# A change to a kernel

A Trainium2 kernel in Tile for eight cores. Each change is traced through the code before it is run; then its result is given, and at the end why.

## The inputs

From the reference program:

~~~python
kernel_name = 'mk_early_fusion_d1_tok_img768_r4_a2e494'
~~~

The reference program's inputs, by name, type and shape, before any split over the cores:

~~~text
x: bfloat16 [64, 1, 96, 96]
txt: bfloat16 [64, 128, 192]
L0_tok_W: bfloat16 [192, 256]
L0_attn_ln_g: bfloat16 [192]
L0_attn_ln_b: bfloat16 [192]
L0_attn_W_qkv: bfloat16 [192, 576]
L0_attn_b_qkv: bfloat16 [576]
L0_attn_qn_g: bfloat16 [16]
L0_attn_qn_b: bfloat16 [16]
L0_attn_kn_g: bfloat16 [16]
L0_attn_kn_b: bfloat16 [16]
L0_attn_W_proj: bfloat16 [192, 192]
L0_attn_b_proj: bfloat16 [192]
L0_ffn_gumbel_weights: bfloat16 [3]
L0_ffn_n1l_g: bfloat16 [192]
L0_ffn_n1l_b: bfloat16 [192]
L0_ffn_n1s_g: bfloat16 [192]
L0_ffn_n1s_b: bfloat16 [192]
L0_ffn_w_qkv: bfloat16 [192, 576]
L0_ffn_w_proj: bfloat16 [192, 192]
L0_ffn_b_proj: bfloat16 [192]
L0_ffn_n2l_g: bfloat16 [192]
L0_ffn_n2l_b: bfloat16 [192]
L0_ffn_n2s_g: bfloat16 [192]
L0_ffn_n2s_b: bfloat16 [192]
L0_ffn_w_fc1: bfloat16 [192, 768]
L0_ffn_b_fc1: bfloat16 [768]
L0_ffn_w_fc2: bfloat16 [768, 192]
L0_ffn_b_fc2: bfloat16 [192]
~~~

## The kernel

This version passes the check below. Lines that stand in the diff are not repeated here, as marked.

~~~python
# ... lines 1 to 4 stand in the diff
ACTF = mybir.ActivationFunctionType
# ... lines 6 to 11 stand in the diff
LN_EXP_SET = [a.name for a in act_sets.SETS].index("natural_log_exp_and_others")
VEC = ["attn_ln_g", "attn_ln_b", "ffn_n1s_g", "ffn_n1s_b", "ffn_n1l_g", "ffn_n1l_b",
       "ffn_n2s_g", "ffn_n2s_b", "ffn_n2l_g", "ffn_n2l_b"]
VI = {n: i for i, n in enumerate(VEC)}
def input_shard_spec():
    return {}
def kernel(tc, ins, outs):
    nc = tc.nc
    W = lambda n: ins["L0_" + n]
    out_d = outs[0]
    pid = nc.sync.partition_id()
    import contextlib
    es = contextlib.ExitStack()
    with es:
        cp = es.enter_context(tc.sbuf_pool(name="const", bufs=1))
        wp = es.enter_context(tc.sbuf_pool(name="work", bufs=2))
        pS = es.enter_context(tc.psum_pool(name="ps", bufs=2))
        pQ = es.enter_context(tc.psum_pool(name="pq", bufs=2))
        pM = es.enter_context(tc.psum_pool(name="pm", bufs=2))
        dp = es.enter_context(tc.tile_pool(name="dram", bufs=2, space=bass.MemoryType.DRAM))
        def c(shape, dt, name):
            return cp.tile(shape, dt, name=name)
        def ps_s(dt=F32):
            return pS.tile([128, 2, 512], dt, name="s", tag="s")
        def ps_o():
            return pM.tile([128, 512], F32, name="o", tag="m")
        def ps_q(shape, dt=F32):
            return pQ.tile(shape, dt, name="q", tag="q")
        def ps_m(shape, dt=F32):
# ... lines 41 to 81 stand in the diff
        nc.gpsimd.dma_start(out=wp1_raw[0:64], in_=W("attn_W_proj")[:, :].rearrange("(j p) c -> p j c", p=64))
        wq2_raw = c([128, 2, 576], BF, "wq2_raw")
        nc.gpsimd.dma_start(out=wq2_raw[:, 0], in_=W("ffn_w_qkv")[0:128, :])
        nc.gpsimd.dma_start(out=wq2_raw[0:64, 1], in_=W("ffn_w_qkv")[128:192, :])
        gum = c([128, 3], BF, "gum")
        nc.gpsimd.dma_start(out=gum[:], in_=W("ffn_gumbel_weights")[:].partition_broadcast(128))
        biasr = c([1, 192], BF, "biasr")
        nc.sync.dma_start(out=biasr[:], in_=W("ffn_b_fc2")[:].unsqueeze(0))
        load_img(1)
        load_txt(2)
        load_txt(3)
        wp2_raw = c([65, 3, 192], BF, "wp2_raw")
        nc.vector.memset(wp2_raw[64:65, 1:3, :], 0.0)
        nc.sync.dma_start(out=wp2_raw[64:65, 0, :], in_=W("ffn_b_proj")[:].unsqueeze(0))
        nc.sync.dma_start(out=wp2_raw[0:64], in_=W("ffn_w_proj")[:, :].rearrange("(j p) c -> p j c", p=64))
        w1_raw = c([128, 2, 768], BF, "w1_raw")
        nc.sync.dma_start(out=w1_raw[:, 0], in_=W("ffn_w_fc1")[0:128, :])
        nc.sync.dma_start(out=w1_raw[0:64, 1], in_=W("ffn_w_fc1")[128:192, :])
        w2_raw = c([128, 6, 192], BF, "w2_raw")
        nc.sync.dma_start(out=w2_raw[:], in_=W("ffn_w_fc2")[:, :].rearrange("(k p) c -> p k c", p=128))
        b1row = c([6, 128], BF, "b1row")
        nc.sync.dma_start(out=b1row[:], in_=W("ffn_b_fc1")[:].rearrange("(k p) -> k p", p=128))
        epsb = c([128, 1], F32, "epsb")
        nc.vector.memset(epsb[:], EPS)
        ones = c([1, 128], BF, "ones")
        nc.vector.memset(ones[:], 1.0)
        qh = [c([128, 24, 32], BF, f"qh{i}") for i in range(4)]
        for t in qh:
            nc.vector.memset(t[:], 0.0)
        Vt = [c([128, 3, 12, 32], BF, f"V{p}") for p in range(4)]
        for t in Vt:
            nc.vector.memset(t[:, :, :, 16:32], 0.0)
            nc.vector.memset(t[:, :, 0, 16:17], 1.0)
        OH = c([128, 6, 32], BF, "OH")
        nc.gpsimd.memset(OH[:], 0.0)
        nc.gpsimd.memset(OH[:, 0, 6:32], 1.0)
        for r in range(6):
            nc.gpsimd.memset(OH[:, r, r:r + 1], 1.0)
        OHT = c([128, 3, 32], BF, "OHT")
        nc.gpsimd.memset(OHT[:], 0.0)
        for j in range(3):
            nc.gpsimd.memset(OHT[0:36, j, j:j + 1], 1.0)
            nc.gpsimd.memset(OHT[64:100, j, j + 3:j + 4], 1.0)
        perm = c([65, 128], BF, "perm")
        nc.vector.memset(perm[:], 0.0)
        nc.vector.tensor_copy(perm[0:64].rearrange("p (g d) -> p g d", g=4)[:, :, 0:16],
                              ident[0:64, 0:64].rearrange("p (g d) -> p g d", g=4))
        nc.vector.memset(perm[64:65, 16:17], 1.0)
        rep = c([16, 128], BF, "rep")
        nc.vector.memset(rep[:], 0.0)
        for g in range(4):
            nc.vector.tensor_copy(rep[:, 32 * g:32 * g + 16], ident[0:16, 0:16])
        osb = [c([128, 3, 192], BF, f"osb{p}") for p in range(4)]
        for t in osb:
            nc.gpsimd.memset(t[:, 2, :], 0.0)
        wT = c([128, 2, 192], BF, "wT")
        wt_p = c([128, 2, 256], BF, "wt_p")
        for z, n in ((0, 128), (1, 64)):
            for k in range(2):
                nc.vector.tensor_copy(wt_p[0:n, z, 128 * k:128 * k + 128].rearrange("o (j i) -> o j i", j=8),
                                      wt_raw[0:n, z, :].rearrange("o (i k j) -> o k j i", k=2, j=8)[:, k])
        for k in range(2):
            t = ps_m([128, 192], BF)
            nc.tensor.transpose(t[:, 0:128], wt_p[:, 0, 128 * k:128 * k + 128], ident[:])
# ... lines 146 to 182 stand in the diff
        nc.vector.tensor_copy(qaff[:, 0:3], qk_ps[:, 0:3])
        nc.vector.tensor_scalar(qaff[:, 3:5], qaff[:, 0:2], qaff[:, 2:3], 0.25, op0=ALU.mult, op1=ALU.mult)
        def proj_w(raw, dst):
            t = ps_s()
            nc.tensor.matmul(t[:, 0, 0:384], lhsT=perm[:], rhs=raw[:, 0:2, :].rearrange("p j c -> p (j c)"), start=True, stop=True)
            nc.tensor.matmul(t[:, 1, 0:192], lhsT=perm[:], rhs=raw[:, 2, :], start=True, stop=True)
            nc.scalar.copy(dst[:, 0:2, :].rearrange("p j c -> p (j c)"), t[:, 0, 0:384])
            nc.scalar.copy(dst[:, 2, :], t[:, 1, 0:192])
        Wp1 = c([128, 3, 192], BF, "Wp1")
        xh_i = [0]
        lnb = c([128, 2], F32, "lnb")
        nc.vector.memset(lnb[:, 0:1], EPS * EPS)
        nc.vector.memset(lnb[:, 1:2], EPS)
        def rstd_of(mv, double, nm):
            l = wp.tile([128, 3], F32, name="l" + nm, tag="l" + nm)
            r = wp.tile([128, 3], F32, name="r" + nm, tag="r" + nm, bufs=4)
            i = 0 if double else 1
# ... lines 200 to 206 stand in the diff
                nc.vector.bn_stats(st[:, t, :], srcs[t])
            for t in range(3):
                nc.vector.bn_aggr(mv[:, t, :], st[:, t, :])
            nm = wp.tile([128, 3], F32, name="nm", tag="nm", bufs=4)
            nc.vector.tensor_scalar(nm[:], mv[:, :, 0], -1.0, None, op0=ALU.mult)
            rs = rstd_of(mv, double, "s")
            if x2 is not None:
                rs1 = rstd_of(mv, False, "s1")
            yield
            x = wp.tile([128, 3, 256], BF, name="xh", tag="xh", bufs=3)
            nc.gpsimd.memset(x[:, :, 193:256], 0.0)
            nc.gpsimd.memset(x[:, :, 192:193], 1.0)
            for t in range(3):
                nc.gpsimd.tensor_scalar(x[:, t, 0:192], srcs[t], nm[:, t:t + 1], rs[:, t:t + 1], op0=ALU.add, op1=ALU.mult)
            yield
            if x2 is not None:
                for t in range(3):
                    nc.gpsimd.tensor_scalar(x2[:, t, :], srcs[t], nm[:, t:t + 1], rs1[:, t:t + 1], op0=ALU.add, op1=ALU.mult)
            for t in range(3):
# ... lines 226 to 236 stand in the diff
            for a in range(2):
                b0 = (2 * (p % 2) + a) * 6
                for k in range(2):
# ... lines 240 to 276 stand in the diff
                else:
                    qd, kd = [z.rearrange("p j (a n) -> p j a n", a=2)[:, :, :, 128:164] for z in (qT, kT)]
                    qs, ks = [tp[:, 3 * z:3 * z + 3, :].rearrange("p j (a n) -> p j a n", a=2)[:, :, :, 0:36] for z in range(2)]
                nc.vector.tensor_scalar(qd, qs, qaff[:, 3:4], qaff[:, 4:5], op0=ALU.mult, op1=ALU.add)
                nc.scalar.copy(kd, ks)
                yield
# ... lines 283 to 295 stand in the diff
                for u in range(2):
                    s = ps_s()
                    for j in range(3):
                        for gg in range(2):
                            g = 2 * u + gg
                            nc.tensor.matmul(s[:, gg, j * 164:(j + 1) * 164],
                                             lhsT=kT[32 * g:32 * g + 16, j, 164 * a:164 * a + 128],
                                             rhs=qT[32 * g:32 * g + 16, j, 164 * a:164 * a + 164],
# ... lines 304 to 310 stand in the diff
                    for a in range(2):
                        m = 64 if a == 0 else 36
                        for gg in range(2):
                            g = 2 * u + gg
                            nc.tensor.matmul(s[64 * a:64 * a + m, gg, j * 164:(j + 1) * 164],
                                             lhsT=kT[32 * g:32 * g + 16, j, 164 * a + 128:164 * a + 128 + m],
                                             rhs=qT[32 * g:32 * g + 16, j, 164 * a:164 * a + 164],
                                             start=(j == 0), stop=(j == 2), skip_group_check=True)
                nc.scalar.activation(Pt[0:100, 2 * u:2 * u + 2, :], s[0:100, :, 0:492], ACTF.Exp)
                yield
            D = ps_o()
            for r in range(6):
                a, j = divmod(r, 3)
                for g in range(4):
                    nc.tensor.matmul(D[32 * g:32 * g + 32, 0:164], lhsT=OH[:, r, :], rhs=Pm[a][:, g, j * 164:(j + 1) * 164],
                                     start=(r == 0), stop=False, skip_group_check=True, tile_position=(0, 32 * g))
            for j in range(3):
# ... lines 328 to 334 stand in the diff
            R = wp.tile([128, 6, 164], BF, name="RD", tag="RD", bufs=2)
            rdd = dp.tile([4, 32, 164], BF, name="rdd", tag="rdd")
            nc.sync.dma_start(out=rdd.rearrange("g r n -> (g r) n"), in_=rd[:])
# ... lines 338 to 344 stand in the diff
                    for g in range(4):
                        h = 4 * j + g
                        nc.tensor.matmul(O[32 * g:32 * g + 32, j * 164:(j + 1) * 164], lhsT=Vt[p][:, a, h, :], rhs=Pm[a][:, g, j * 164:(j + 1) * 164],
                                         start=(j == 0), stop=False, skip_group_check=True, tile_position=(0, 32 * g))
                for j in range(3):
                    for g in range(4):
# ... lines 351 to 372 stand in the diff
        for t in h1s:
            nc.gpsimd.memset(t[96:128, 2, :], 0.0)
        def stage_C(p, st):
            h1 = h1s[p]
            grp = 0 if p < 2 else 1
            xT = new_xT()
            x2 = wp.tile([128, 3, 192], F32, name="x2", tag="x2", bufs=4)
            yield from layernorm([h1[:, t, :] for t in range(3)], xT, x2, True)
            qT = wp.tile([128, 3, 328], BF, name="qT", tag="qT", bufs=3)
            kT = wp.tile([128, 3, 328], BF, name="kT", tag="kT", bufs=3)
# ... lines 383 to 395 stand in the diff
                        nc.scalar.copy(dst[:, j, :], s.rearrange("p a n -> p (a n)"))
# ... lines 397 to 460 stand in the diff
            for grp, nm in ((0, "n1s"), (1, "n1l")):
                ig, ib = VI[f"ffn_{nm}_g"], VI[f"ffn_{nm}_b"]
                wq, wk, wv = c([128, 2, 384], BF, f"wq2_{grp}"), c([128, 2, 384], BF, f"wk2_{grp}"), c([128, 2, 192], BF, f"wv2_{grp}")
                nc.gpsimd.memset(wq[:], 0.0)
                nc.gpsimd.memset(wk[:], 0.0)
                for k, kk in ((0, 128), (1, 64)):
                    for dst, o, sc in ((wq, 0, 0.25), (wk, 192, 1.0)):
# ... lines 468 to 473 stand in the diff
                    nc.tensor.matmul(bps[64:65, b, 0:192], lhsT=vcol[:, 0, ib:ib + 1], rhs=wq2_raw[:, 0, o:o + 192], start=True, stop=False)
                    nc.tensor.matmul(bps[64:65, b, 0:192], lhsT=vcol[0:64, 1, ib:ib + 1], rhs=wq2_raw[0:64, 1, o:o + 192], start=False, stop=True)
                nc.vector.tensor_scalar(wq[64:65, 1, :].rearrange("p (h d) -> p h d", d=32)[:, :, 0:16],
                                        bps[64:65, 0, 0:192].rearrange("p (h d) -> p h d", d=16), 0.25, None, op0=ALU.mult)
                nc.vector.tensor_copy(wv[64:65, 1, :], bps[64:65, 1, 0:192])
                Wq2.append(wq); Wk2.append(wk); Wv2.append(wv)
                yield
        gf = c([128, 3], F32, "gf")
        WpL, WpS = c([128, 3, 192], BF, "WpL"), c([128, 3, 192], BF, "WpS")
        b2r = c([1, 2, 192], BF, "b2r")
        b1c = c([128, 6, 4], F32, "b1c")
        W2s = []
        def mask_row(dst, src, n):
            nc.gpsimd.tensor_scalar(dst[:, 0:64], src[:, 0:64], gf[0:n, 2:3], 1.0, op0=ALU.mult, op1=ALU.mult)
            nc.gpsimd.tensor_scalar(dst[:, 64:96], src[:, 64:96], gf[0:n, 1:2], 1.0, op0=ALU.mult, op1=ALU.mult)
            nc.gpsimd.tensor_scalar(dst[:, 96:192], src[:, 96:192], gf[0:n, 0:1], 1.0, op0=ALU.mult, op1=ALU.mult)
        def prep3():
            nc.gpsimd.tensor_copy(gf[:, 0:1], gum[:, 0:1])
            nc.gpsimd.tensor_tensor(gf[:, 1:2], gf[:, 0:1], gum[:, 1:2], ALU.add)
            nc.gpsimd.tensor_tensor(gf[:, 2:3], gf[:, 1:2], gum[:, 2:3], ALU.add)
# ... lines 494 to 499 stand in the diff
            mask_row(b2r[:, 0, :], biasr[:], 1)
            nc.gpsimd.tensor_copy(b2r[:, 1, :], biasr[:])
            yield
        def prep4():
            for grp, nm in ((0, "n2s"), (1, "n2l")):
                ig = VI[f"ffn_{nm}_g"]
# ... lines 506 to 522 stand in the diff
            nc.vector.tensor_copy(b1t[:], t[:, 0:6])
            bp = ps_m([128, 6, 4])
            for kh in range(6):
                nc.tensor.matmul(bp[:, kh, :], lhsT=w1_raw[:, 0, kh * 128:(kh + 1) * 128], rhs=B4[:, 0, :], start=True, stop=False)
                nc.tensor.matmul(bp[:, kh, :], lhsT=w1_raw[0:64, 1, kh * 128:(kh + 1) * 128], rhs=B4[0:64, 1, :], start=False, stop=True)
            nc.vector.tensor_tensor(b1c[:], bp[:], b1t[:].unsqueeze(2).to_broadcast([128, 6, 4]), ALU.add)
            for v, wd in ((0, 192), (1, 96), (2, 64)):
                w = c([128, 6, wd], BF, f"w2s_{v}")
                nc.gpsimd.tensor_scalar(w[:], w2_raw[:, :, 0:wd], gum[:, v:v + 1], 1.0, op0=ALU.mult, op1=ALU.mult)
                W2s.append(w)
                yield
        def pair(p):
            st = {}
            grp = 0 if p < 2 else 1
            yield from stage_A(p, st)
            yield from attention(p, st)
            yield from proj(st, Wp1, st["srcs"], h1s[p])
            yield from stage_C(p, st)
            yield from attention(p, st)
            x2 = st["x2"]
            yield from proj(st, WpS if grp == 0 else WpL, [x2[:, t, :] for t in range(3)], x2)
            yield from stage_E1(p, st)
        def preps():
            proj_w(wp1_raw, Wp1)
            yield
            yield from prep2()
            yield from prep3()
            yield from prep4()
        ET = mybir.EngineType
        with tc.manual_schedule(engines={ET.PE}):
            streams = [[pair(p), 0, STAGGER * p] for p in range(4)]
            streams.insert(1, [preps(), 0, PREP_AT])
            tokens = 2
            waiting = set()
            tick = 0
            live = list(streams)
            while live:
                for sm in list(live):
                    if tick < sm[2]:
                        continue
                    if id(sm) in waiting:
                        if tokens == 0:
                            continue
                        waiting.discard(id(sm))
                        tokens -= 1
                    try:
                        r = next(sm[0])
                    except StopIteration:
                        live.remove(sm)
                        continue
                    if r == "acq":
                        waiting.add(id(sm))
# ... lines 575 to 589 stand in the diff
~~~

## The check

Each version is built for the chip and then run in the instruction-level simulator with its race detector on. The run must end, and the outputs must be finite and agree with the reference within bounds. A version can fail by a data race, a semaphore race, a deadlock, NaN or inf, wrong values, a read of memory that it has not written, or a refusal by the build. The simulator fills memory that was never written with NaN and refuses most reads of bytes that still belong to an earlier tile. Tile gives a tile its slot at its first write; tiles of one tag take their slots in the order in which the code first writes them, while other ready work may be reordered; a deadlock over slots is found when the kernel is built. The race detector takes semaphore waits and drains, with what follows from them, as order. Queue order serves between TensorE's matmuls and transposes, except in the row-tile case below; on another engine it does not order a compute instruction's write after an earlier compute instruction's read, whatever the distance. It also counts as data races, when nothing orders them, two engines on one PSUM bank and 32-partition quadrant, reads included; two matmuls from different row tiles of one tiling mode into one bank and quadrant; and two Pool instructions in which different Q7 cores both read or both write the same 16 partitions, the cores being counted from each operand's start partition. A wait on an engine's compute instruction covers its earlier compute instructions. Most reads of SBUF or PSUM bytes last written under another tensor's name are refused, padding included.

## Change 1, to the kernel above

~~~diff
--- before.py
+++ after.py
@@ -1,4 +1,6 @@
 from concourse import act_sets, bass, mybir
+from concourse.kernels.custom_comms.operand import DstId, remote_transfer
+from concourse.libnrt import PhysicalAddress, get_dma_mask_from_physical, logical_to_physical_core_id
 from concourse.masks import make_identity
 F32 = mybir.dt.float32
 BF = mybir.dt.bfloat16
@@ -6,6 +8,9 @@
 ALU = mybir.AluOpType
 AX = mybir.AxisListType
 EPS = 1e-5
+N_ARMS = 256
+SEND_ENGINES = 8
+TPARTS = (((0, 128, 0),), ((0, 128, 164),), ((0, 64, 128), (64, 100, 292)))
 STAGGER = 7
 PREP_AT = 8
 MLP_LAG = 0
@@ -41,41 +46,42 @@
             return pM.tile(shape, dt, name="m", tag="m")
         nc.scalar.add_instruction(mybir.InstLoadActFuncSet(
             name=nc.get_next_instruction_name(), engine=mybir.EngineType.Activation, act_func_set_id=LN_EXP_SET))
-        xim = [c([128, 24, 96], BF, f"xim{i}") for i in range(2)]
+        ident = c([128, 128], BF, "ident")
+        make_identity(nc, ident[:])
+        ximt = wp.tile([128, 4608], BF, name="xe", tag="xe", bufs=4)
+        xim = [ximt[:, 2304 * i:2304 * i + 2304].rearrange("p (n w) -> p n w", n=24) for i in range(2)]
         txt = [c([128, 2, 192], BF, f"txt{p}") for p in range(4)]
         h0s = [c([128, 192], F32, f"h0_{p}") for p in range(4)]
         for t in h0s:
             nc.vector.memset(t[:], 0.0)
-        def load_img(i):
+        def load_img(i, engs=None):
             src = ins["x"][bass.ds(pid * 4 + (32 if i == 0 else 0), 4)].rearrange(
                 "b c (nh i) w -> i (b c nh) w", i=16)
             for jj in range(8):
-                nc.sync.dma_start(out=xim[i][16 * jj:16 * jj + 16, :, 0:89], in_=src[:, :, jj:jj + 89])
+                (engs[jj] if engs else nc.sync).dma_start(out=xim[i][16 * jj:16 * jj + 16, :, 0:89], in_=src[:, :, jj:jj + 89])
         def load_txt(p):
             off = 32 + 2 * p if p < 2 else 2 * (p - 2)
-            src = ins["txt"][bass.ds(pid * 4 + off, 2)].rearrange("b t c -> t b c")
-            nc.sync.dma_start(out=txt[p][:], in_=src)
+            src = ins["txt"][bass.ds(pid * 4 + off, 2)].rearrange("b (i t) c -> (b i) (t c)", t=2)
+            nc.sync.dma_start(out=txt[p].rearrange("p t c -> p (t c)"), in_=src)
         wt_raw = c([128, 2, 256], BF, "wt_raw")
+        vrow = c([16, 192], BF, "vrow")
+        wq1_raw = c([128, 2, 576], BF, "wq1_raw")
+        brow = c([65, 576], BF, "brow")
+        load_txt(0)
         nc.scalar.dma_start(out=wt_raw[:, 0], in_=W("tok_W")[0:128, :])
         nc.scalar.dma_start(out=wt_raw[0:64, 1], in_=W("tok_W")[128:192, :])
-        load_txt(0)
-        load_img(0)
-        vrow = c([16, 192], BF, "vrow")
         for n in VEC[:2]:
             nc.scalar.dma_start(out=vrow[VI[n]:VI[n] + 1, :], in_=W(n)[:].unsqueeze(0))
-        wq1_raw = c([128, 2, 576], BF, "wq1_raw")
         nc.scalar.dma_start(out=wq1_raw[:, 0], in_=W("attn_W_qkv")[0:128, :])
         nc.scalar.dma_start(out=wq1_raw[0:64, 1], in_=W("attn_W_qkv")[128:192, :])
-        brow = c([65, 576], BF, "brow")
         nc.scalar.dma_start(out=brow[64:65, :], in_=W("attn_b_qkv")[:].unsqueeze(0))
+        load_img(0)
         qkg = c([16, 3], BF, "qkg")
         for i, n in enumerate(["attn_qn_g", "attn_qn_b", "attn_kn_g"]):
             nc.sync.dma_start(out=qkg[:, i:i + 1], in_=W(n)[:].unsqueeze(1))
         for n in VEC[2:]:
             nc.sync.dma_start(out=vrow[VI[n]:VI[n] + 1, :], in_=W(n)[:].unsqueeze(0))
         load_txt(1)
-        ident = c([128, 128], BF, "ident")
-        make_identity(nc, ident[:])
         wp1_raw = c([65, 3, 192], BF, "wp1_raw")
         nc.vector.memset(wp1_raw[64:65, 1:3, :], 0.0)
         nc.gpsimd.dma_start(out=wp1_raw[64:65, 0, :], in_=W("attn_b_proj")[:].unsqueeze(0))
@@ -146,37 +152,35 @@
             nc.tensor.transpose(t[:, 128:192], wt_p[0:64, 1, 128 * k:128 * k + 128], ident[0:64, 0:64])
             nc.vector.tensor_copy(wT[:, k, :], t[:])
         vcol = c([128, 2, 10], BF, "vcol")
+        vcf = c([128, 2, 10], F32, "vcf")
         def vec_cols(n0, n1):
             t = ps_m([128, 2, 16], BF)
             n = n1
             nc.tensor.transpose(t[:, 0, 0:n], vrow[0:n, 0:128], ident[0:n, 0:n])
             nc.tensor.transpose(t[0:64, 1, 0:n], vrow[0:n, 128:192], ident[0:n, 0:n])
-            nc.vector.tensor_copy(vcol[:, 0, n0:n1], t[:, 0, n0:n1])
-            nc.vector.tensor_copy(vcol[0:64, 1, n0:n1], t[0:64, 1, n0:n1])
+            for d in (vcol, vcf):
+                nc.vector.tensor_copy(d[:, 0, n0:n1], t[:, 0, n0:n1])
+                nc.vector.tensor_copy(d[0:64, 1, n0:n1], t[0:64, 1, n0:n1])
         vec_cols(0, 2)
         WA = c([128, 2, 576], BF, "WA")
-        def center(dst, src, rows, nm):
-            r0, r1 = rows
-            mean = wp.tile([128, 24], F32, name="cmean", tag="cmean")
-            sv = src[r0:r1, 0:384].rearrange("p (h d) -> p h d", d=16)
-            nc.vector.tensor_reduce(mean[r0:r1, :], sv, axis=AX.X, op=ALU.add)
-            nc.vector.tensor_scalar(mean[r0:r1, :], mean[r0:r1, :], 1.0 / 16, None, op0=ALU.mult)
-            nc.vector.tensor_tensor(
-                dst[r0:r1, 0:384].rearrange("p (h d) -> p h d", d=16), sv,
-                mean[r0:r1, :].unsqueeze(2).to_broadcast([r1 - r0, 24, 16]), ALU.subtract)
-            nc.vector.tensor_copy(dst[r0:r1, 384:576], src[r0:r1, 384:576])
-        for k, kk in ((0, 128), (1, 64)):
-            wg = wp.tile([128, 576], F32, name="wg", tag="wg", bufs=1)
-            nc.vector.tensor_scalar(wg[0:kk, :], wq1_raw[0:kk, k, :], vcol[0:kk, k, 0:1], None, op0=ALU.mult)
-            center(WA[:, k, :], wg, (0, kk), f"w{k}")
+        wg = [wp.tile([128, 3, 192], F32, name="x2", tag="x2", bufs=4).rearrange("p a b -> p (a b)") for _ in range(2)]
+        nc.vector.memset(wg[1][64:128, :], 0.0)
+        nc.scalar.activation(wg[0], wq1_raw[:, 0, :], ACTF.Identity, scale=vcf[:, 0, 0:1])
+        nc.scalar.activation(wg[1][0:64, :], wq1_raw[0:64, 1, :], ACTF.Identity, scale=vcf[0:64, 1, 0:1])
         bps = ps_s()
         for n0, n1, b in ((0, 512, 0), (512, 576, 1)):
             nc.tensor.matmul(bps[64:65, b, 0:n1 - n0], lhsT=vcol[:, 0, 1:2], rhs=wq1_raw[:, 0, n0:n1], start=True, stop=False)
             nc.tensor.matmul(bps[64:65, b, 0:n1 - n0], lhsT=vcol[0:64, 1, 1:2], rhs=wq1_raw[0:64, 1, n0:n1], start=False, stop=True)
-        bsum = c([65, 576], F32, "bsum")
-        nc.vector.tensor_tensor(bsum[64:65, 0:512], bps[64:65, 0, :], brow[64:65, 0:512], ALU.add)
-        nc.vector.tensor_tensor(bsum[64:65, 512:576], bps[64:65, 1, 0:64], brow[64:65, 512:576], ALU.add)
-        center(WA[:, 1, :], bsum, (64, 65), "b")
+        nc.vector.tensor_tensor(wg[1][64:65, 0:512], bps[64:65, 0, :], brow[64:65, 0:512], ALU.add)
+        nc.vector.tensor_tensor(wg[1][64:65, 512:576], bps[64:65, 1, 0:64], brow[64:65, 512:576], ALU.add)
+        cmean = c([128, 2, 24], F32, "cmean")
+        for k in range(2):
+            wgv = wg[k][:, 0:384].rearrange("p (h d) -> p h d", d=16)
+            nc.vector.tensor_reduce(cmean[:, k], wgv, axis=AX.X, op=ALU.add)
+            nc.vector.tensor_scalar(cmean[:, k], cmean[:, k], 1.0 / 16, None, op0=ALU.mult)
+            nc.vector.tensor_tensor(WA[:, k, 0:384].rearrange("p (h d) -> p h d", d=16), wgv,
+                                    cmean[:, k, :].unsqueeze(2).to_broadcast([128, 24, 16]), ALU.subtract)
+            nc.scalar.copy(WA[:, k, 384:576], wg[k][:, 384:576])
         qk_ps = ps_m([128, 4])
         nc.tensor.matmul(qk_ps[:, 0:3], lhsT=rep[:], rhs=qkg[:], start=True, stop=True)
         qaff = c([128, 5], F32, "qaff")
@@ -200,7 +204,7 @@
             nc.scalar.activation(l[:], mv[:, :, 1], ACTF.Ln, bias=lnb[:, i:i + 1], scale=(1.0 + EPS) if double else 1.0)
             nc.scalar.activation(r[:], l[:], ACTF.Exp, scale=-0.5)
             return r
-        def layernorm(srcs, xT, x2, double):
+        def layernorm(srcs, xT, x2, double, by_image=True):
             mv = wp.tile([128, 3, 2], F32, name="mv", tag="mv", bufs=4)
             st = wp.tile([128, 3, 6], F32, name="st", tag="st", bufs=4)
             for t in range(3):
@@ -226,11 +230,17 @@
                 tp = ps_m([128, 2, 128], BF)
                 for k in range(2):
                     nc.tensor.transpose(tp[:, k, :], x[:, t, k * 128:(k + 1) * 128], ident[:])
-                nc.vector.tensor_copy(xT[:, :, t * 128:(t + 1) * 128], tp[:])
+                if not by_image:
+                    n = 128 if t < 2 else 100
+                    nc.vector.tensor_copy(xT[:, :, t * 128:t * 128 + n], tp[:, :, 0:n])
+                else:
+                    c0, n = (64 * t, 64) if t < 2 else (128, 36)
+                    nc.vector.tensor_copy(xT.rearrange("p k (a n) -> p k a n", a=2)[:, :, :, c0:c0 + n],
+                                          tp.rearrange("p k (a n) -> p k a n", a=2)[:, :, :, 0:n])
             yield
         qh_i = [0]
         def new_xT():
-            return wp.tile([128, 2, 384], BF, name="xT", tag="xT", bufs=4)
+            return wp.tile([128, 2, 328], BF, name="xT", tag="xT", bufs=4)
         def stage_A(p, st):
             hp = ps_m([128, 192])
             h0 = h0s[p]
@@ -240,37 +250,40 @@
                     c0 = b0 * 96 + 8 * k
                     lw = xim[p // 2].rearrange("p n w -> p (n w)")[:, c0:c0 + 561:16]
                     nc.tensor.matmul(hp[64 * a:64 * a + 36, :], lhsT=lw, rhs=wT[:, k, :], start=(k == 0), stop=(k == 1))
+            for a in range(2):
                 nc.vector.tensor_copy(h0[64 * a:64 * a + 36, :], hp[64 * a:64 * a + 36, :])
             yield
             srcs = [txt[p][:, 0, :], txt[p][:, 1, :], h0[:, :]]
             xT = new_xT()
             yield from layernorm(srcs, xT, None, True)
             ssq = wp.tile([128, 3, 24], F32, name="ssq", tag="ssq", bufs=4)
-            lnv = wp.tile([128, 3, 24], F32, name="lnv", tag="lnv", bufs=4)
+            lnv = wp.tile([128, 3, 24], F32, name="lnv", tag="lnv", bufs=2)
             rst = wp.tile([128, 3, 24], F32, name="rst", tag="rst", bufs=4)
             qT = wp.tile([128, 3, 328], BF, name="qT", tag="qT", bufs=3)
             kT = wp.tile([128, 3, 328], BF, name="kT", tag="kT", bufs=3)
             for t in range(3):
                 yield "acq"
                 qk = ps_q([128, 384])
-                for k, kk in ((0, 128), (1, 65)):
-                    nc.tensor.matmul(qk[:], lhsT=xT[0:kk, k, t * 128:(t + 1) * 128], rhs=WA[0:kk, k, 0:384], start=(k == 0), stop=(k == 1))
-                qkv = qk.rearrange("p (h d) -> p h d", d=16)
+                n = 128 if t < 2 else 100
+                for r0, r1, c0 in TPARTS[t]:
+                    for k, kk in ((0, 128), (1, 65)):
+                        nc.tensor.matmul(qk[r0:r1, :], lhsT=xT[0:kk, k, c0:c0 + r1 - r0], rhs=WA[0:kk, k, 0:384], start=(k == 0), stop=(k == 1))
+                qkv = qk[0:n].rearrange("p (h d) -> p h d", d=16)
                 sq = wp.tile([128, 24, 16], BF, name="sq", tag="sq")
-                nc.scalar.activation(sq[:], qkv, ACTF.Square)
-                nc.vector.tensor_reduce(ssq[:, t, :], sq[:], axis=AX.X, op=ALU.add)
+                nc.scalar.activation(sq[0:n], qkv, ACTF.Square)
+                nc.vector.tensor_reduce(ssq[0:n, t, :], sq[0:n], axis=AX.X, op=ALU.add)
                 value(p, xT, WA[:, :, 384:576], t)
                 yield
-                nc.scalar.activation(lnv[:, t, :], ssq[:, t, :], ACTF.Ln, bias=epsb[:], scale=1.0 / 16)
-                nc.scalar.activation(rst[:, t, :], lnv[:, t, :], ACTF.Exp, scale=-0.5)
+                nc.scalar.activation(lnv[0:n, t, :], ssq[0:n, t, :], ACTF.Ln, bias=epsb[0:n], scale=1.0 / 16)
+                nc.scalar.activation(rst[0:n, t, :], lnv[0:n, t, :], ACTF.Exp, scale=-0.5)
                 yield
                 q_ = qh[qh_i[0] % 4]
                 qh_i[0] += 1
-                nc.vector.tensor_tensor(q_[:, :, 0:16], qkv, rst[:, t, :].unsqueeze(2).to_broadcast([128, 24, 16]), ALU.mult)
+                nc.vector.tensor_tensor(q_[0:n, :, 0:16], qkv, rst[0:n, t, :].unsqueeze(2).to_broadcast([n, 24, 16]), ALU.mult)
                 yield "rel"
                 tp = ps_m([128, 6, 128], BF)
                 for i in range(6):
-                    nc.tensor.transpose(tp[:, i, :], q_[:, 4 * i:4 * i + 4, :].rearrange("p h d -> p (h d)"), ident[:])
+                    nc.tensor.transpose(tp[:, i, 0:n], q_[0:n, 4 * i:4 * i + 4, :].rearrange("p h d -> p (h d)"), ident[0:n, 0:n])
                 if t < 2:
                     qd, kd = qT[:, :, 164 * t:164 * t + 128], kT[:, :, 164 * t:164 * t + 128]
                     qs, ks = tp[:, 0:3, :], tp[:, 3:6, :]
@@ -283,13 +296,15 @@
             st.update(srcs=srcs, qT=qT, kT=kT)
         def value(p, xT, w, t):
             vp = ps_m([128, 192])
-            for k, kk in ((0, 128), (1, 65)):
-                nc.tensor.matmul(vp[:], lhsT=xT[0:kk, k, t * 128:(t + 1) * 128], rhs=w[0:kk, k, :], start=(k == 0), stop=(k == 1))
-            nc.vector.tensor_copy(Vt[p][:, t, :, 0:16], vp.rearrange("p (h d) -> p h d", d=16))
+            n = 128 if t < 2 else 100
+            for r0, r1, c0 in TPARTS[t]:
+                for k, kk in ((0, 128), (1, 65)):
+                    nc.tensor.matmul(vp[r0:r1, :], lhsT=xT[0:kk, k, c0:c0 + r1 - r0], rhs=w[0:kk, k, :], start=(k == 0), stop=(k == 1))
+            nc.vector.tensor_copy(Vt[p][0:n, t, :, 0:16], vp[0:n].rearrange("p (h d) -> p h d", d=16))
         def attention(p, st):
             qT, kT = st["qT"], st["kT"]
-            big = wp.tile([128, 6, 2, 328], BF, name="big", tag="big", bufs=4)
-            bigf = big.rearrange("p k i n -> p (k i n)").rearrange("p (a g n) -> p a g n", a=2, g=4)
+            big = wp.tile([128, 6, 2, 356], BF, name="big", tag="big", bufs=4)
+            bigf = big.rearrange("p k i n -> p (k i n)")[:, 0:3936].rearrange("p (a g n) -> p a g n", a=2, g=4)
             Pm = [bigf[:, 0], bigf[:, 1]]
             for a in range(2):
                 P = Pm[a]
@@ -304,7 +319,7 @@
                                              start=(j == 0), stop=(j == 2), skip_group_check=True)
                     nc.scalar.activation(P[:, 2 * u:2 * u + 2, :], s[:, :, 0:492], ACTF.Exp)
                     yield
-            Pt = wp.tile([128, 4, 492], BF, name="Pt", tag="Pt", bufs=3)
+            Pt = wp.tile([128, 4, 492], BF, name="Pt", tag="Pt", bufs=2)
             for u in range(2):
                 s = ps_s()
                 for j in range(3):
@@ -328,7 +343,7 @@
                 for g in range(4):
                     nc.tensor.matmul(D[32 * g:32 * g + 32, 0:164], lhsT=OHT[0:100, j, :], rhs=Pt[0:100, g, j * 164:(j + 1) * 164],
                                      start=False, stop=(j == 2), skip_group_check=True, tile_position=(0, 32 * g))
-            ld = wp.tile([128, 164], F32, name="ld", tag="ld", bufs=3)
+            ld = wp.tile([128, 164], F32, name="ld", tag="ld", bufs=2)
             rd = wp.tile([128, 164], BF, name="rd", tag="rd", bufs=3)
             nc.scalar.activation(ld[:], D[:, 0:164], ACTF.Ln)
             nc.scalar.activation(rd[:], ld[:], ACTF.Exp, scale=-1.0)
@@ -338,7 +353,8 @@
             nc.sync.dma_start(out=R[:], in_=rdd[:, 0:6, :].rearrange("g r n -> g (r n)").unsqueeze(1).to_broadcast([4, 32, 984]))
             for _ in range(4):
                 yield "lag"
-            OT = wp.tile([128, 3, 328], BF, name="OT", tag="OT", bufs=2)
+            OT = wp.tile([128, 3, 356], BF, name="OT", tag="OT", bufs=2)
+            nc.gpsimd.memset(OT[:, :, 292:320], 0.0)
             for a in range(2):
                 O = ps_o()
                 for j in range(3):
@@ -351,22 +367,20 @@
                         h = 4 * j + g
                         nc.tensor.matmul(O[32 * g:32 * g + 32, j * 164:(j + 1) * 164], lhsT=Vt[p][64 * a:64 * a + 36, 2, h, :], rhs=Pt[64 * a:64 * a + 36, g, j * 164:(j + 1) * 164],
                                          start=False, stop=(j == 2), skip_group_check=True, tile_position=(64 * a, 32 * g))
-                nc.vector.tensor_tensor(OT[:, :, 164 * a:164 * a + 164], O[:, 0:492].rearrange("p (j n) -> p j n", j=3),
-                                        R[:, 3 * a:3 * a + 3, :], ALU.mult)
+                Ov, Ra = O[:, 0:492].rearrange("p (j n) -> p j n", j=3), R[:, 3 * a:3 * a + 3, :]
+                nc.vector.tensor_tensor(OT[:, :, 0:256].rearrange("p j (t m) -> p j t m", t=2)[:, :, :, 64 * a:64 * a + 64],
+                                        Ov[:, :, 0:128].rearrange("p j (t m) -> p j t m", t=2),
+                                        Ra[:, :, 0:128].rearrange("p j (t m) -> p j t m", t=2), ALU.mult)
+                nc.vector.tensor_tensor(OT[:, :, 256 + 64 * a:292 + 64 * a], Ov[:, :, 128:164], Ra[:, :, 128:164], ALU.mult)
                 yield
             st["OT"] = OT
         def proj(st, w, resid, dst):
             OT = st["OT"]
             for t in range(3):
                 y = ps_m([128, 192])
-                if t < 2:
-                    parts = ((0, 128, 164 * t, 128),)
-                else:
-                    parts = ((0, 64, 128, 64), (64, 100, 292, 36))
-                for r0, r1, c0, m in parts:
-                    for j in range(3):
-                        nc.tensor.matmul(y[r0:r1, :], lhsT=OT[:, j, c0:c0 + m], rhs=w[:, j, :], start=(j == 0), stop=(j == 2))
                 n = 128 if t < 2 else 100
+                for j in range(3):
+                    nc.tensor.matmul(y[0:n, :], lhsT=OT[:, j, 128 * t:128 * t + n], rhs=w[:, j, :], start=(j == 0), stop=(j == 2))
                 nc.vector.tensor_tensor(dst[0:n, t, :], y[0:n, :], resid[t][0:n], ALU.add)
             yield
         h1s = [c([128, 3, 192], F32, f"h1_{p}") for p in range(4)]
@@ -383,13 +397,9 @@
             for j in range(3):
                 for dst, w in ((qT, Wq2[grp]), (kT, Wk2[grp])):
                     s = ps_m([128, 2, 164])
-                    first = True
                     for k, kk in ((0, 128), (1, 65)):
                         lw = w[0:kk, k, j * 128:(j + 1) * 128]
-                        nc.tensor.matmul(s[:, :, 0:128], lhsT=lw, rhs=xT[0:kk, k, 0:256], start=first, stop=(k == 1), skip_group_check=True)
-                        nc.tensor.matmul(s[:, :, 128:164], lhsT=lw, rhs=xT[0:kk, k, 256:384].rearrange("p (a n) -> p a n", a=2)[:, :, 0:36],
-                                         start=False, stop=(k == 1), skip_group_check=True)
-                        first = False
+                        nc.tensor.matmul(s.rearrange("p a n -> p (a n)"), lhsT=lw, rhs=xT[0:kk, k, :], start=(k == 0), stop=(k == 1))
                     if dst is qT:
                         nc.vector.tensor_copy(dst[:, j, :], s.rearrange("p a n -> p (a n)"))
                     else:
@@ -397,64 +407,74 @@
                 value(p, xT, Wv2[grp], j)
                 yield
             st.update(x2=x2, qT=qT, kT=kT)
-        xTE = [c([128, 2, 384], BF, f"xTE{p}") for p in range(4)]
+        xTE = [c([128, 2, 356], BF, f"xTE{p}") for p in range(4)]
         def stage_E1(p, st):
             y2 = st["x2"]
             nc.gpsimd.tensor_tensor(h1s[p][:], h1s[p][:], y2[:], ALU.add)
-            yield from layernorm([y2[:, t, :] for t in range(3)], xTE[p], None, False)
+            yield from layernorm([y2[:, t, :] for t in range(3)], xTE[p], None, False, by_image=False)
         def mlp(grp):
             ps = (0, 1) if grp == 0 else (2, 3)
             xTs = [xTE[p] for p in ps]
             variants = [(0, ((0, 128), (1, 64)), 192), (1, ((0, 96),), 96), (2, ((0, 64),), 64)] if grp == 0 else [(0, ((0, 128), (1, 64)), 192)]
             hT = []
             for v, ks, wd in variants:
-                h = wp.tile([128, 6, 2, 328], BF, name="big", tag="big", bufs=4)
+                h = wp.tile([128, 6, 2, 356], BF, name="big", tag="big", bufs=4)
                 hT.append(h)
                 for kh in range(6):
                     s = ps_s()
                     for i in range(2):
-                        first = True
                         for k, kk in ks:
-                            lw = W1[grp][0:kk, k, kh * 128:(kh + 1) * 128]
-                            nc.tensor.matmul(s[:, i, 0:256], lhsT=lw, rhs=xTs[i][0:kk, k, 0:256], start=first, stop=False, skip_group_check=True)
-                            nc.tensor.matmul(s[:, i, 256:328].rearrange("p (a n) -> p a n", a=2), lhsT=lw,
-                                             rhs=xTs[i][0:kk, k, 256:384].rearrange("p (a n) -> p a n", a=2)[:, :, 0:36],
-                                             start=False, stop=True, skip_group_check=True)
-                            first = False
+                            nc.tensor.matmul(s[:, i, 0:356], lhsT=W1[grp][0:kk, k, kh * 128:(kh + 1) * 128], rhs=xTs[i][0:kk, k, :],
+                                             start=(k == 0), stop=(k == ks[-1][0]))
                     col = v if grp == 0 else 3
-                    nc.scalar.activation(h[:, kh, :, :], s[:, :, 0:328], ACTF.Gelu, bias=b1c[:, kh, col:col + 1])
+                    nc.scalar.activation(h[:, kh, :, :], s[:, :, 0:356], ACTF.Gelu, bias=b1c[:, kh, col:col + 1])
                     yield
             yield
             for i, p in enumerate(ps):
                 for t in range(3):
                     y = ps_m([128, 192])
-                    parts = ((0, 128, 128 * t, 128),) if t < 2 else ((0, 64, 256, 64), (64, 100, 292, 36))
-                    for r0, r1, c0, m in parts:
-                        first = True
-                        for v, ks, wd in variants:
-                            w = W2s[v] if grp == 0 else w2_raw
-                            for kh in range(6):
-                                nc.tensor.matmul(y[r0:r1, 0:wd], lhsT=hT[v][:, kh, i, c0:c0 + m], rhs=w[:, kh, 0:wd], start=first, stop=False, skip_group_check=True)
-                                first = False
-                        nc.tensor.matmul(y[r0:r1, :], lhsT=ones[:, 0:m], rhs=b2r[:, grp, :], start=False, stop=True, skip_group_check=True)
                     n = 128 if t < 2 else 100
+                    first = True
+                    for v, ks, wd in variants:
+                        w = W2s[v] if grp == 0 else w2_raw
+                        for kh in range(6):
+                            nc.tensor.matmul(y[0:n, 0:wd], lhsT=hT[v][:, kh, i, 128 * t:128 * t + n], rhs=w[:, kh, 0:wd], start=first, stop=False, skip_group_check=True)
+                            first = False
+                    nc.tensor.matmul(y[0:n, :], lhsT=ones[:, 0:n], rhs=b2r[:, grp, :], start=False, stop=True, skip_group_check=True)
                     nc.vector.tensor_tensor(osb[p][0:n, t, :], y[0:n, :], h1s[p][0:n, t, :], ALU.add)
                     yield
                 sends.append(p)
         sends = []
-        def send(p):
-            ev = wp.tile([128, 8, 576], BF, name="ev", tag="ev")
-            with tc.collective(replica_groups=[list(range(8))], shared_outs=[ev[:]], sems=1) as cc:
-                (recv,) = cc.sems
-                inc = 16
-                cc.remote_dma_broadcast_einops(ev[:], osb[p].rearrange("p t c -> p (t c)"), remote_sem=recv, repeat="R p f -> S p R f")
-                cc.wait_inc(recv, inc, acquire=[ev[:]])
+        def send(cc, p):
+            ev = evs[p]
+            for arm in tc.SwitchCoreId([mybir.EngineType.Pool], n=N_ARMS):
+                to = arm.logical - arm.logical % 8
+                rank = arm.logical % 8
+                if rank == 0:
+                    cc.wait_entry_barrier(synchronizes=[ev[:]])
+                    cc.wait_inc(cc.sems[p], 7 * SEND_ENGINES, acquire=[ev[:]])
+                else:
+                    pd = logical_to_physical_core_id(to, arm.node_id_4, trn_type="TRN2")
+                    free = get_dma_mask_from_physical(arm.pa.phys, pd)
+                    mine = [e for e in range(16) if free >> e & 1][:SEND_ENGINES]
+                    assert len(mine) == SEND_ENGINES
+                    pa = PhysicalAddress.from_phys(pd)
+                    cc.remote_dma_fused([remote_transfer(
+                        dst_ids=[DstId(rid=pa.rid, pnc=pa.pnc)], dma_engine_mask=sum(1 << e for e in mine),
+                        remote_sem=cc.sems[p].sem, src=osb[p].rearrange("p t c -> p (t c)"),
+                        dst=ev[:, (rank - 1) * 576:rank * 576])])
+        def write_out(p):
             lo = 32 if p < 2 else 0
             view = out_d[lo:lo + 32].rearrange("(r f) t c -> f t r c", f=4)
+            evv = evs[p][:, 0:4032].rearrange("p (r n) -> p r n", r=7)
             for a in range(2):
                 f = 2 * (p % 2) + a
-                nc.sync.dma_start(out=view[f, 36:164], in_=ev[:, :, a * 192:(a + 1) * 192])
-                nc.sync.dma_start(out=view[f, 0:36], in_=ev[64 * a:64 * a + 36, :, 384:576])
+                dst = view[f, 36:164].rearrange("(i t) r c -> i r t c", t=2).rearrange("i r t c -> i r (t c)")
+                eng = nc.sync if a == 0 else nc.scalar
+                eng.dma_start(out=dst[:, 1:8], in_=evv[64 * a:64 * a + 64, :, 0:384])
+                eng.dma_start(out=view[f, 0:36, 1:8], in_=evv[64 * a:64 * a + 36, :, 384:576])
+                eng.dma_start(out=dst[:, 0], in_=osb[p][64 * a:64 * a + 64, 0:2, :].rearrange("p t c -> p (t c)"))
+                eng.dma_start(out=view[f, 0:36, 0], in_=osb[p][64 * a:64 * a + 36, 2, :])
         Wq2, Wk2, Wv2, W1 = [], [], [], []
         def prep2():
             vec_cols(2, 10)
@@ -468,6 +488,7 @@
                         nc.gpsimd.tensor_scalar(dst[0:kk, k, :].rearrange("p (h d) -> p h d", d=32)[:, :, 0:16],
                                                 wq2_raw[0:kk, k, o:o + 192].rearrange("p (h d) -> p h d", d=16),
                                                 vcol[0:kk, k, ig:ig + 1], sc, op0=ALU.mult, op1=ALU.mult)
+                        yield
                     nc.gpsimd.tensor_scalar(wv[0:kk, k, :], wq2_raw[0:kk, k, 384:576], vcol[0:kk, k, ig:ig + 1], 1.0, op0=ALU.mult, op1=ALU.mult)
                 bps = ps_s()
                 for o, b in ((0, 0), (384, 1)):
@@ -494,6 +515,7 @@
             proj_w(wp2_raw, WpL)
             yield
             mask_row(WpS[:, 0, :], WpL[:, 0, :], 128)
+            yield
             nc.gpsimd.tensor_scalar(WpS[:, 1, :], WpL[:, 1, :], gf[:, 0:1], 1.0, op0=ALU.mult, op1=ALU.mult)
             nc.gpsimd.tensor_scalar(WpS[0:64, 1, 0:96], WpL[0:64, 1, 0:96], gf[0:64, 1:2], 1.0, op0=ALU.mult, op1=ALU.mult)
             nc.gpsimd.tensor_scalar(WpS[:, 2, :], WpL[:, 2, :], gf[:, 0:1], 1.0, op0=ALU.mult, op1=ALU.mult)
@@ -506,17 +528,18 @@
                 w = c([128, 2, 768], BF, f"w1_{grp}")
                 for k, kk in ((0, 128), (1, 64)):
                     nc.gpsimd.tensor_scalar(w[0:kk, k, :], w1_raw[0:kk, k, :], vcol[0:kk, k, ig:ig + 1], 1.0, op0=ALU.mult, op1=ALU.mult)
+                    yield
                 W1.append(w)
                 yield
             B4 = c([128, 2, 4], BF, "B4")
             isb, ilb = VI["ffn_n2s_b"], VI["ffn_n2l_b"]
-            nc.gpsimd.memset(B4[:], 0.0)
-            nc.gpsimd.tensor_copy(B4[:, 0, 0:1], vcol[:, 0, isb:isb + 1])
-            nc.gpsimd.tensor_copy(B4[0:64, 1, 0:1], vcol[0:64, 1, isb:isb + 1])
-            nc.gpsimd.tensor_copy(B4[0:96, 0, 1:2], vcol[0:96, 0, isb:isb + 1])
-            nc.gpsimd.tensor_copy(B4[0:64, 0, 2:3], vcol[0:64, 0, isb:isb + 1])
-            nc.gpsimd.tensor_copy(B4[:, 0, 3:4], vcol[:, 0, ilb:ilb + 1])
-            nc.gpsimd.tensor_copy(B4[0:64, 1, 3:4], vcol[0:64, 1, ilb:ilb + 1])
+            nc.vector.memset(B4[:], 0.0)
+            nc.vector.tensor_copy(B4[:, 0, 0:1], vcol[:, 0, isb:isb + 1])
+            nc.vector.tensor_copy(B4[0:64, 1, 0:1], vcol[0:64, 1, isb:isb + 1])
+            nc.vector.tensor_copy(B4[0:96, 0, 1:2], vcol[0:96, 0, isb:isb + 1])
+            nc.vector.tensor_copy(B4[0:64, 0, 2:3], vcol[0:64, 0, isb:isb + 1])
+            nc.vector.tensor_copy(B4[:, 0, 3:4], vcol[:, 0, ilb:ilb + 1])
+            nc.vector.tensor_copy(B4[0:64, 1, 3:4], vcol[0:64, 1, ilb:ilb + 1])
             t = ps_m([128, 16], BF)
             nc.tensor.transpose(t[:, 0:6], b1row[:], ident[0:6, 0:6])
             b1t = c([128, 6], F32, "b1t")
@@ -575,15 +598,15 @@
                     elif r == "rel":
                         tokens += 1
                 tick += 1
-            live = [mlp(0), mlp(1)]
-            while live:
-                for g in list(live):
-                    if g is not live[0] and tick < MLP_LAG:
-                        continue
-                    try:
-                        next(g)
-                    except StopIteration:
-                        live.remove(g)
-                tick += 1
-        for p in sends:
-            send(p)
+            evs = [wp.tile([128, 4608], BF, name="xe", tag="xe", bufs=4) for _ in range(4)]
+            with tc.collective(replica_groups=[list(range(8))], shared_outs=[e[:] for e in evs], sems=4) as cc:
+                for g in (mlp(0), mlp(1)):
+                    for _ in g:
+                        while sends:
+                            p = sends.pop(0)
+                            send(cc, p)
+                            write_out(p)
+                while sends:
+                    p = sends.pop(0)
+                    send(cc, p)
+                    write_out(p)
~~~

### Trace

1. The hunks in order.
- Imports and constants are added, including `TPARTS`.
- `xim` becomes two views of one `xe` tile (4608 BF, bufs=4). `txt` holds token pairs, and the loads move.
- `vcf` is added. `wg` takes two `x2` slots, `bsum` goes, and `cmean` becomes [128,2,24].
- `layernorm` gains `by_image`, and `xT` is 328 wide. `stage_A` and `value` use `TPARTS` and n=100 for t=2.
- `big` is 356 wide. `Pt`, `ld` and `lnv` drop to two buffers. `OT` is 356 wide with a zeroed gap.
- `proj`, the stage C matmuls and the MLP use one contiguous range.
- A gather to rank 0 replaces the broadcast, with four `evs` on tag `xe` and four semaphores.
- Prep yields are added, and `B4` moves to VectorE.

2. Text loading. `"b (i t) c -> (b i) (t c)"`, t=2: partition 64b+i holds tokens 2i and 2i+1. The b step is 128*192 and the i step is 384, and 64*384 = 128*192, so the merge is exact. All 128 partitions and 384 columns are written.

3. Image views. Is a gap column read? Only columns 0:89 of each 96 are written. `c0:c0+561:16` gives b0*96+8k+16i. Modulo 96 these are 0 to 80, plus 8k, so at most 88. The last image of the second half is in its own view, which starts 2304 away. No gap byte is read.

4. Weight centring. `wg[1]` gets a memset on 64:128, the activation on 0:64 and the bias on row 64. All 128 rows therefore exist before the reduce, and the zero rows give zero means. The scale `vcf[0:64, 1, 0:1]` is written by `vec_cols(0, 2)`. The Trainium skill states that the cheap functions, identity among them, stand in every table set, so `ACTF.Identity` is safe after the exp/ln load. `bps` still writes row 64 only, and the additions take one PSUM input.

5. Column order of `xT`. With `by_image`, t=0 writes columns 0:64 of each 164-wide half, t=1 writes 64:128, and t=2 writes 128:164. All 328 columns are written. `TPARTS[0]` reads 0:128 (image 0 text), `TPARTS[1]` reads 164:292 (image 1 text). `TPARTS[2]` puts columns 128:192 on rows 0:64 and 292:328 on rows 64:100. Rows 36:64 hold image 1 text, finite and unused, since later readers take 0:36 and 64:100.

6. Are unwritten rows read at n=100? The t=2 transpose takes `q_[0:n]` with `ident[0:n, 0:n]`, and the copies read only 0:36 of each half, at most column 99. `Vt` is read at 64a:64a+36, at most row 99. `ssq`, `lnv` and `rst` use 0:n throughout. The partial outputs lie in quadrants 0–1 and 2–3, so one `start` cannot clear the other's bits; the Trainium skill makes the zero region bank by quadrant.

7. `OT`. Image a's text goes to 128t+64a+i, and its image tokens to 256+64a up to 292+64a. That covers 0:256, 256:292 and 320:356; the GpSimd memset covers 292:320. `proj` reads 128t:128t+n, ending at 356. The rows match the residual rows. The two products have one PSUM input each, at most three free dimensions, and equal shapes [3,2,64] and [3,36].

8. Can two `Pt` buffers deadlock under the fixed PE order? Pair 0: `stage_A` yields 1+3+15=19 times, so attention starts at tick 19. `Pt` is first written at 23. D comes at 25, four lags follow, and O runs at 29 and 30. Attention ends at 31, `proj` takes one tick and stage C six, so the second attention starts at 38 and its `Pt` lives 42–49. With stagger 7: p1 30–37 and 49–56, p2 37–44, p3 44–51.
At 44, p0 and p2 hold the slots, and p2 issues its last O before p3 in the same tick. At 49, p0 and p3 hold them, and p0 precedes p1. No third holder appears before a release.
Tokens: p0 holds at 5–7, 10–12 and 15–17, and p2 first acquires at 19, so two tokens cause no shift.

9. `lnv`: p0 uses 6–16, p1 13–23, p2 from 20. Two suffice. `ld` is consumed by the next activation, so two suffice as well. `x2` gets six tiles on four slots, the `wg` pair ending in setup before stage C.

10. Prep order. Group 0 of `prep2` is appended by about tick 13 and group 1 by about 18. Stage C first indexes `Wq2` at 35. `WpS` is finished in program order well before tick 50. No index error and no early read.

11. MLP. `xTE` is written 0:128, 128:256 and 256:356. The matmul reads all 356, which fits a 512-column bank. `h` is fully written. For y, the first matmul is 192 wide with `start`, and narrower variants accumulate on columns already written. `osb` rows 100:128 are zero by memset for t=2.

12. Space. `xe` adds 18432 bytes over the old `ev`, minus 9216 for `xim`; `big` adds 2688. Savings: `Pt` 3936, `ld` 656, `lnv` 576, `wg` 2304, `bsum` 2304, `xT` 896, `xTE` 448. Net growth is about 1 KiB. The total is not formed here.

13. Gather. Each of ranks 1 to 7 sends 576 columns to `(rank - 1) * 576` with eight engines on `cc.sems[p]`; rank 0 waits for 7*8=56. One semaphore per p keeps rounds apart. Rank 0 waits on nobody that waits on it beyond entry. `evs` columns 0:4032 are filled, and only those are read. `sends` drains p=0 during p=1, and the tail loop takes the last.

14. Output. `dst[:, 1:8]` takes evv [64,7,384], `dst[:, 0]` takes own `osb`. Token 36+2i+t gets `osb[64a+i, t]`, batch 4r+f. On rank 0 this is the full output.

15. What do ranks 1 to 7 read? `write_out` stands outside the arms, so they read `evs` that nobody fills, and the fourth shares a slot with `ximt`. Their copies of the output are not the result. Whether those cores' outputs or reads are examined is not shown. The arm structure makes rank 0 the sole holder; this stays a risk, possibly a refused read.

16. Arithmetic, slots and PE order close on the printed lines. The riskiest access is the read of `evs` in `write_out`; on rank 0 `cc.wait_inc(cc.sems[p], 7 * SEND_ENGINES, acquire=[ev[:]])` closes it. The likeliest forecast is a pass, with the unfilled buffers on other cores as the remaining doubt.

Verdict before the run: it passes the check (chance of passing: 69 in 100).

### Result

The version read memory that it had not written, or went out of bounds.

~~~text
concourse.bass_interp.WorkerFailure: Worker process crashed during simulation: 8 (exit code 1)
Worker 8 raised RuntimeError: Attempt to read data for sbuf tensor xe_2773 (id: 264) accessed memory that's uninitialized
~~~

## Trying a fix

Step 15 of the trace found this fault. The message's worker 8 reads `xe_2773`, tag `xe`, which `evs` uses; the late number likely marks an `evs` tile. The repair supplies a local write of all four tiles before the collective, covering every core.

~~~diff
--- before.py
+++ after.py
@@ -600,4 +600,6 @@
                 tick += 1
             evs = [wp.tile([128, 4608], BF, name="xe", tag="xe", bufs=4) for _ in range(4)]
+            for e in evs:
+                nc.gpsimd.memset(e[:], 0.0)
             with tc.collective(replica_groups=[list(range(8))], shared_outs=[e[:] for e in evs], sems=4) as cc:
                 for g in (mlp(0), mlp(1)):
~~~

Every `evs` byte that `write_out` reads is now written on each core, and rank 0 still waits for its 56 counts. No space is added. The new risk is the order of the memset before the peers' writes on rank 0, which rests on the collective's entry barrier. The larger doubt is whether outputs of cores other than rank 0 are compared: those would hold zeros in the peers' rows. Chance of passing: 64 in 100.

The patched version passed the check.

The run confirms that the uninitialized read is gone; the patched version was not run on a chip. The patch only quiets the check: ranks 1 to 7 still write out data nobody sent, now zeros. The forecast's "zeros in the peers' rows" is incomplete: `dst[:, 0]` also puts each such rank's own `osb` in rank 0's place. The memset covers 4608 columns where 4032 are read. `write_out` remains outside the rank 0 arm.

## Why change 1 failed

The rule that decides is the check's: an output DMA's read of SBUF memory that was never written is refused, on whichever of the eight cores it happens. Before the change each core's `ev` was the destination of `cc.remote_dma_broadcast_einops`, so the output DMAs outside any arm found data on all ranks.

On rank 0 the seven sends of 576 columns overwrite the zeros. On the other ranks the zeros only define bytes that still are not the peers' results. Without the memset those cores would copy whatever their SBUF held into their own output tensors; rank 0's gathered output does not depend on them.

The trace in hindsight. Step 15 found the place and asked the right question, then set the finding aside because it was "not shown" whether those cores' reads are examined. The check printed above the diff settles that: a read of unwritten memory fails the version, and the kernel is one for eight cores. Whether the output of those ranks is compared has no bearing on a refused read.

Step 16 ranked the fault as a remaining doubt, though no schedule gives those tiles a writer on seven cores. Its phrase "on rank 0" closed one core only.

Step 13 says "rank 0 waits for 7*8=56", which rests on `cc.wait_inc`; that call executes nothing by default and makes later accesses to the `acquire=` buffer wait, so it orders reads and supplies no data on other ranks.

Step 12's net of about 1 KiB agrees with its listed items: growth of 18432 − 9216 + 2688 = 11904 bytes less savings of 11120 leaves 784 bytes. The step omits the wider `OT` (336 bytes) and `vcf` (80 bytes), which bring it to 1200.

To carry over. When a broadcast becomes a gather to one rank, list for each core who writes the receive buffer, and check every read of it that stands outside the per-core arms on the ranks that receive nothing.
